# A change to a kernel

A Trainium2 kernel in raw Bass. Each change is traced through the code before it is run; then its result is given, and at the end why.

## The inputs

From the reference program:

~~~python
kernel_name = 'mk_seq_postln_d1_jaxref_r4_f7f307'
_drawn_inputs = setup_inputs
def setup_inputs(seed: int=0):
    np.random.seed(seed)
    _w = jnp.asarray
    def _L0_attn_setup():
        import jax, jax.numpy as jnp
        import numpy as np
        N_HEAD = 16
        key = jax.random.key(seed)
        k1, k2, k3, k4, k5 = jax.random.split(key, 5)
        B, T, C = (8, 512, 256)
        hs = C // N_HEAD
        return {'ids': jax.random.normal(k1, (B, T, C), dtype=jnp.float32), 'qkv_w': jax.random.normal(k2, (3 * hs, C), dtype=jnp.float32) * C ** (-0.5), 'qkv_b': jax.random.normal(k3, (3 * hs,), dtype=jnp.float32) * 0.02, 'proj_w': jax.random.normal(k4, (C, C), dtype=jnp.float32) * C ** (-0.5), 'proj_b': jax.random.normal(k5, (C,), dtype=jnp.float32) * 0.02}
    _L0_attn_in = _L0_attn_setup()
    def _L0_ffn_setup():
        import jax, jax.numpy as jnp
        import numpy as np
        H_DIM, E_DIM = (256, 128)
        N_SHARED, N_ROUTED, TOP_K = (2, 16, 4)
        B, S = (4, 512)
        key = jax.random.key(seed)
        ks = jax.random.split(key, 6)
        sc = 1.0 / np.sqrt(H_DIM)
        ec = 1.0 / np.sqrt(E_DIM)
        return {'x': jax.random.normal(ks[0], (B, S, H_DIM), dtype=jnp.float32), 'shared_up': jax.random.uniform(ks[1], (N_SHARED, E_DIM, H_DIM), jnp.float32, -sc, sc), 'shared_down': jax.random.uniform(ks[2], (N_SHARED, H_DIM, E_DIM), jnp.float32, -ec, ec), 'routed_up': jax.random.uniform(ks[3], (N_ROUTED, E_DIM, H_DIM), jnp.float32, -sc, sc), 'routed_down': jax.random.uniform(ks[4], (N_ROUTED, H_DIM, E_DIM), jnp.float32, -ec, ec), 'router_w': jax.random.uniform(ks[5], (N_ROUTED, H_DIM), jnp.float32, -sc, sc)}
    _L0_ffn_in = _L0_ffn_setup()
    _d = {'L0_attn_ids': _L0_attn_in['ids'], 'L0_attn_qkv_w': _L0_attn_in['qkv_w'], 'L0_attn_qkv_b': _L0_attn_in['qkv_b'], 'L0_attn_proj_w': _L0_attn_in['proj_w'], 'L0_attn_proj_b': _L0_attn_in['proj_b'], 'L0_ffn_shared_up': _L0_ffn_in['shared_up'], 'L0_ffn_shared_down': _L0_ffn_in['shared_down'], 'L0_ffn_routed_up': _L0_ffn_in['routed_up'], 'L0_ffn_routed_down': _L0_ffn_in['routed_down'], 'L0_ffn_router_w': _L0_ffn_in['router_w']}
    _x0 = _d['L0_attn_ids']
    _d['L0_attn_ids'] = jax.random.normal(jax.random.fold_in(jax.random.key(seed), 1), (4, 2048, 256), dtype=_x0.dtype)
    del _x0
    return _d
def setup_inputs(seed=0):
    import zlib
    import numpy as np
    out = dict(_drawn_inputs(seed))
    spreads = {}
    factors = {'L0_attn_proj_b': 200.0}
    for name, (base, spread) in spreads.items():
        noise = np.random.default_rng([zlib.crc32(name.encode()), seed]).standard_normal(out[name].shape)
        drawn = base * np.exp(spread * noise) if base else spread * noise
        out[name] = jnp.asarray(drawn.astype(out[name].dtype))
    for name, factor in factors.items():
        out[name] = (out[name] * factor).astype(out[name].dtype)
    return out
~~~

## The kernel

This version passes the check below. Parts that the changes do not touch are left out, as marked.

~~~python
from contextlib import ExitStack
import concourse.bass as bass
from concourse import mybir
ALU = mybir.AluOpType
ACT = mybir.ActivationFunctionType
AX = mybir.AxisListType
F32 = mybir.dt.float32
F32R = mybir.dt.float32r
P = 128
# ... lines 10 to 15 stand in the diff
T = 512
NCH = T // P
NT = B * SEQ // T
TPB = SEQ // T
LAG = 3
NUP = 3
RING = 6
GRP = 4
NG = NRT // GRP
PAD = 8 - TOPK
WCH = 3
EPS = 1e-5
EULER = 2.718281828459045
def build(nc, x, xt, qkv_wt, qkv_b, proj_wt, proj_b, up_t, down_t, router_t, out):
    ctx = ExitStack()
    with ctx:
        def sb(name, shape, dt=F32):
            return ctx.enter_context(nc.sbuf_tensor(name, shape, dt))
        def bank(name):
            return ctx.enter_context(nc.psum_tensor(name, [P, 512], F32))
        def sem(name):
            return ctx.enter_context(nc.semaphore(name))
        up_hi, up_lo = (sb(n, [P, NE, KH, P], F32R) for n in ("up_hi", "up_lo"))
# ... lines 39 to 48 stand in the diff
        x1_tok = sb("x1_tok", [P, 2, NCH, C])
# ... lines 50 to 68 stand in the diff
        expd = sb("expd", [P, NCH, NRT])
        lmax, lsum, linv = sb("lmax", [P, NCH]), sb("lsum", [P, NCH]), sb("linv", [P, NCH])
        probs = sb("probs", [P, NCH, NRT + PAD])
        top8 = sb("top8", [P, NCH, 8])
        chosen = sb("chosen", [P, NCH, 8])
        unchosen = sb("unchosen", [P, NCH, NRT + PAD])
        gate_tok = sb("gate_tok", [P, NCH, NRT])
        bearer = sb("bearer", [P, 1])
        gate_t = sb("gate_t", [NRT, T])
        gate_dram = nc.dram_tensor("gate_dram", [NRT, T], F32).ap()
# ... lines 79 to 107 stand in the diff
            def __init__(self, n):
                self.stats = sb(f"{n}_stats", [P, NCH, 6])
                self.sums = sb(f"{n}_sums", [P, NCH, 2])
                self.apart = sb(f"{n}_apart", [P, NCH])
                self.within = sb(f"{n}_within", [P, NCH])
# ... lines 113 to 116 left out
                self.summed = sem(f"{n}_summed")
                self.stat_done = sem(f"{n}_stat_done")
                self.sums_done = sem(f"{n}_sums_done")
                self.apart_done = sem(f"{n}_apart_done")
                self.within_done = sem(f"{n}_within_done")
                self.between_done = sem(f"{n}_between_done")
                self.var_done = sem(f"{n}_var_done")
                self.rstd_done = sem(f"{n}_rstd_done")
                self.shift_done = sem(f"{n}_shift_done")
                self.done = sem(f"{n}_done")
        ln1, ln2 = Norm("ln1"), Norm("ln2")
        exp_done = sem("exp_done")
        x_v = x.rearrange("(n c p) f -> n p c f", p=P, c=NCH)
        out_v = out.rearrange("(n c p) f -> n p c f", p=P, c=NCH)
        tokens = [slice(c * P, (c + 1) * P) for c in range(NCH)]
        halves = tokens
        def wait(eng, s, count):
            if not isinstance(count, int) or count > 0:
                eng.wait_ge(s, count)
        def two_halves(ps):
            return ps[:, :].rearrange("p (c f) -> p c f", c=2)
        block = ctx.enter_context(nc.Block())
        @block.sync
        def _(sp):
# ... lines 141 to 154 stand in the diff
                             up_t[:, es]).then_inc(w_in[c], 16)
                sp.dma_start(stage[:, at + n:at + 2 * n].rearrange("p (r f) -> p r f", r=WCH),
                             down_t[:, es]).then_inc(w_in[c], 16)
            def load_xt(p):
                wait(sp, qkv_ps, p)
                sp.dma_start(x_t[:, :, :], xt[p]).then_inc(xt_in, 16)
            def load_x(p):
                wait(sp, ln1.summed, 2 * p)
# ... lines 163 to 169 stand in the diff
                wait(sp, gatet_done, p + 1)
                sp.dma_start(gate_dram[:, :], gate_t[:, :]).then_inc(gate_out, 16)
                sp.wait_ge(gate_out, 16 * (p + 1))
                for g in range(NG):
                    wait(sp, gated, NRT * (p - 1) + GRP * (g + 1))
                    src = gate_dram[g * GRP:(g + 1) * GRP, :].rearrange("r t -> (r t)").partition_broadcast(P)
                    sp.dma_start(gates[:, g * GRP:(g + 1) * GRP, :].rearrange("p r t -> p (r t)"), src)\
# ... lines 177 to 183 stand in the diff
            spread_gates(1)
            with sp.Fori(2, NT - 1) as i:
                load_xt(i + 1)
                store(i - 2)
                load_x(i + 1)
                spread_gates(i)
            store(NT - 3)
# ... lines 191 to 213 stand in the diff
            def exps(p):
                wait(pool, shift_done, p + 1)
                pool.tensor_tensor(expd[:, :, :].rearrange("p c e -> p (c e)"), euler[:, :],
                                   shifted[:, :, :].rearrange("p c e -> p (c e)"), ALU.pow).then_inc(exp_done, 1)
            for p in (0, 1):
                rstd(ln1, p)
                exps(p)
            with pool.Fori(2, NT) as i:
                rstd(ln2, i - 2)
                rstd(ln1, i)
                exps(i)
            rstd(ln2, NT - 2)
# ... lines 226 to 237 stand in the diff
                    act.activation(x1t_hi[:, par, h, :], ps[:, :], ACT.Copy).then_inc(x1hi_done, 1)
            def front_gate(p):
                wait(act, gatet_ps, p + 1)
                wait(act, gate_out, 16 * p)
# ... lines 242 to 266 stand in the diff
                        high(t, u - 1)
                    elif not first:
# ... lines 269 to 290 stand in the diff
                at = (c % 2) * 2 * n
                es = slice(c * WCH, (c + 1) * WCH)
                act.activation(up_hi[:, es].rearrange("p r k e -> p (r k e)"), stage[:, at:at + n], ACT.Copy)\
# ... lines 294 to 304 stand in the diff
            tile(0, 0, first=True)
            with act.Fori(1, NT - 1, 2) as i:
                tile(i, 1)
                tile(i + 1, 0)
            tile(NT - 1, 1, last=True)
            high(NT - 1, NE - 1)
            back_acc(NT - 1)
        @block.tensor
        def _(pe):
            def front_qkv(p):
                wait(pe, xt_in, 16 * (p + 1))
                for c in range(NCH):
                    for h in range(KH):
                        mm = pe.matmul(m0[:, c * 3 * HS:(c + 1) * 3 * HS], x_t[:, h, tokens[c]], w_qkv[:, h, :],
# ... lines 319 to 353 stand in the diff
                wait(pe, ln1.done, NCH * (p + 1))
                for h in range(KH):
# ... lines 356 to 380 stand in the diff
                                          ident[:, :])
                mm.then_inc(back_ps, 1)
            def up(t, u, par):
                if u == 0:
                    wait(pe, x1lo_done, KH * (t + 1))
                n = 0
                for h in range(KH):
                    for a, b in ((up_hi, x1t_hi), (up_hi, x1t_lo), (up_lo, x1t_hi)):
                        mm = pe.matmul(up_ps[u % NUP][:, :], a[:, u, h, :], b[:, par, h, :],
                                       start=n == 0, stop=n == 3 * KH - 1)
                        n += 1
                mm.then_inc(up_done, 1)
            def down(t, u):
                wait(pe, lo_done, NE * t + u + 1)
                if u == 0:
                    wait(pe, acc0_out, t)
                    wait(pe, acc1_out, t)
                for h in range(KH):
                    for n, (a, b) in enumerate(((dn_hi, h_hi), (dn_hi, h_lo), (dn_lo, h_hi))):
                        mm = pe.matmul(acc[h][:, :], a[:, u, halves[h]], b[:, u % RING, :],
                                       start=u == 0 and n == 0, stop=u == NE - 1 and n == 2)
                    if u == NE - 1 and h == 0:
                        mm.then_inc(acc0_done, 1)
                mm.then_inc(down_done, 1)
# ... lines 405 to 420 stand in the diff
                            front_qkt(p)
                        if u == 2:
# ... lines 423 to 454 stand in the diff
                tile(i, 1)
                tile(i + 1, 0)
# ... lines 457 to 463 stand in the diff
                for i in range(2):
                    dve.tensor_tensor(pre_ln[:, 2 * i:2 * i + 2, :], two_halves(ps[i]), res[:, 2 * i:2 * i + 2, :],
                                      ALU.add).then_inc(ln.summed, 1)
                for c in range(NCH):
                    if c % 2 == 0:
                        wait(dve, ln.summed, 2 * n + c // 2 + 1)
                    dve.bn_stats(ln.stats[:, c, :], pre_ln[:, c, :]).then_inc(ln.stat_done, 1)
                wait(dve, ln.stat_done, NCH * (n + 1))
                dve.tensor_tensor(ln.sums[:, :, :], ln.stats[:, :, 1:3], ln.stats[:, :, 4:6], ALU.add)\
                    .then_inc(ln.sums_done, 1)
                dve.tensor_tensor(ln.apart[:, :], ln.stats[:, :, 1], ln.stats[:, :, 4], ALU.subtract)\
                    .then_inc(ln.apart_done, 1)
                wait(dve, ln.sums_done, n + 1)
                dve.tensor_scalar(ln.within[:, :], ln.sums[:, :, 1], 1.0 / C, EPS, ALU.mult, ALU.add)\
                    .then_inc(ln.within_done, 1)
                wait(dve, ln.apart_done, n + 1)
                dve.scalar_tensor_tensor(out=ln.between[:, :], in0=ln.apart[:, :], scalar=0.25, in1=ln.apart[:, :],
                                         op0=ALU.mult, op1=ALU.mult).then_inc(ln.between_done, 1)
                wait(dve, ln.within_done, n + 1)
                wait(dve, ln.between_done, n + 1)
                dve.tensor_tensor(ln.var[:, :], ln.within[:, :], ln.between[:, :], ALU.add).then_inc(ln.var_done, 1)
            def normalise(ln, n, dst):
                wait(dve, ln.rstd_done, n + 1)
                dve.scalar_tensor_tensor(out=ln.shift[:, :], in0=ln.sums[:, :, 0], scalar=-0.5, in1=ln.rstd[:, :],
                                         op0=ALU.mult, op1=ALU.mult).then_inc(ln.shift_done, 1)
                wait(dve, ln.shift_done, n + 1)
                for c in range(NCH):
                    dve.tensor_scalar(dst[:, c, :], pre_ln[:, c, :], ln.rstd[:, c:c + 1], ln.shift[:, c:c + 1],
# ... lines 492 to 503 stand in the diff
                wait(dve, kept, p)
                wait(dve, ot_ps, p)
                if even:
                    dve.tensor_scalar(state[:, 0, :], state[:, NCH, :], keep[:, 0:1], None, ALU.mult)\
                        .then_inc(state_done, 1)
                else:
                    dve.tensor_copy(state[:, 0, :], state[:, NCH, :]).then_inc(state_done, 1)
                for c in range(NCH):
# ... lines 512 to 517 stand in the diff
                    dve.tensor_copy(keep[:, 0:1], keep[:, 1:2]).then_inc(kept, 1)
            def front_mask(p):
                wait(dve, scores_ps, p + 1)
                dve.tensor_tensor(scores[:, :, :], m1[:, :].rearrange("p (c t) -> p c t", c=NCH),
                                  causal[:, :].unsqueeze(1).to_broadcast([P, NCH, P]), ALU.mult).then_inc(masked, 1)
            def front_norm(p):
                wait(dve, proj_ps, p + 1)
                wait(dve, x_in, 16 * (p + 1))
                wait(dve, ln2.done, NCH * (p - 1))
                norm(ln1, p, (m0, m2), x_tok)
            def front_x1lo(p, par):
                for h, ps in enumerate((m0, m2)):
                    wait(dve, x1hi_done, KH * p + h + 1)
                    dve.tensor_tensor(x1t_lo[:, par, h, :], ps[:, :], x1t_hi[:, par, h, :].bitcast(F32), ALU.subtract)\
# ... lines 532 to 542 stand in the diff
                wait(dve, lsum_done, p + 1)
                dve.reciprocal(linv[:, :], lsum[:, :]).then_inc(linv_done, 1)
                wait(dve, linv_done, p + 1)
                dve.tensor_tensor(probs[:, :, 0:NRT], expd[:, :, :],
                                  linv[:, :].unsqueeze(2).to_broadcast([P, NCH, NRT]), ALU.mult).then_inc(probs_done, 1)
                wait(dve, probs_done, p + 1)
                dve.memset(bearer[:, :], 0.0)
                for c in range(NCH):
                    dve.max(top8[:, c, :], probs[:, c, 0:NRT]).then_inc(top_done, 1)
                wait(dve, top_done, NCH * (p + 1))
                dve.tensor_copy(chosen[:, :, 0:TOPK], top8[:, :, 0:TOPK]).then_inc(chosen_done, 1)
                wait(dve, chosen_done, p + 1)
                dve.memset(bearer[:, :], 0.0)
                for c in range(NCH):
                    dve.match_replace(unchosen[:, c, :], chosen[:, c, :], probs[:, c, :], 0.0).then_inc(repl_done, 1)
                wait(dve, repl_done, NCH * (p + 1))
                dve.tensor_tensor(gate_tok[:, :, :], probs[:, :, 0:NRT], unchosen[:, :, 0:NRT], ALU.subtract)\
# ... lines 560 to 578 stand in the diff
                    if u > 0:
                        low(t, u - 1)
                    elif not first:
                        low(t - 1, NE - 1)
                    if u >= NSH:
# ... lines 584 to 620 stand in the diff
                at = (c % 2) * 2 * n
# ... lines 622 to 641 stand in the diff
            normalise(ln1, 0, x1_tok[:, 0])
            front_x1lo(0, 0)
            split(2)
            router_shift(0)
            split(3)
            router_gate(0)
            for c in range(4, NE // WCH):
                split(c)
            tile(0, 0, first=True)
            with dve.Fori(1, NT - 1, 2) as i:
                tile(i, 1)
                tile(i + 1, 0)
            tile(NT - 1, 1, last=True)
            low(NT - 1, NE - 1)
            back_acc(NT - 1)
            back_norm(NT - 1, 1, last=True)
            back_out(NT - 1)
def kernel(L0_attn_ids, L0_attn_qkv_w, L0_attn_qkv_b, L0_attn_proj_w, L0_attn_proj_b, L0_ffn_shared_up,
# ... lines 660 to 663 left out
    def halved(w):
        return np.asarray(w).reshape(-1, KH, P).transpose(2, 1, 0)
    x = np.asarray(L0_attn_ids).reshape(B * SEQ, C)
    up = np.concatenate([np.asarray(L0_ffn_shared_up), np.asarray(L0_ffn_routed_up)])
    down = np.concatenate([np.asarray(L0_ffn_shared_down), np.asarray(L0_ffn_routed_down)])
    arrays = {
        "x": x,
        "xt": x.reshape(NT, T, KH, P).transpose(0, 3, 2, 1),
        "qkv_wt": halved(L0_attn_qkv_w),
        "qkv_b": np.asarray(L0_attn_qkv_b),
        "proj_wt": np.asarray(L0_attn_proj_w).reshape(C, HEADS, HS).transpose(2, 1, 0),
        "proj_b": np.asarray(L0_attn_proj_b),
        "up_t": up.reshape(NE, P, KH, P).transpose(3, 0, 2, 1),
        "down_t": down.transpose(2, 0, 1),
        "router_t": halved(L0_ffn_router_w),
# ... lines 679 to 682 left out
    out = nc.dram_tensor("out", (B * SEQ, C), F32, kind="ExternalOutput").ap()
    build(nc, *args, out)
    got = run_bass_kernel_spmd(nc, [arrays], core_ids=[0])
    return got.results[0]["out"].reshape(B, SEQ, C)
~~~

## The check

Each version is built for the chip and then run in the instruction-level simulator with its race detector on. The run must end, and the outputs must be finite and agree with the reference within bounds. A version can fail by a data race, a semaphore race, a deadlock, NaN or inf, wrong values, a read of memory that it has not written, or a refusal by the build. The simulator fills memory that was never written with NaN and refuses most reads of bytes that still belong to an earlier tile. The race detector takes semaphore waits and drains, with what follows from them, as order. Queue order serves between TensorE's matmuls and transposes, except in the row-tile case below; on another engine it does not order a compute instruction's write after an earlier compute instruction's read, whatever the distance. It also counts as data races, when nothing orders them, two engines on one PSUM bank and 32-partition quadrant, reads included; two matmuls from different row tiles of one tiling mode into one bank and quadrant; and two Pool instructions in which different Q7 cores both read or both write the same 16 partitions, the cores being counted from each operand's start partition. A wait on an engine's compute instruction covers its earlier compute instructions. Most reads of SBUF or PSUM bytes last written under another tensor's name are refused, padding included.

## Change 1, to the kernel above

~~~diff
--- before.py
+++ after.py
@@ -10,6 +10,8 @@
 B, SEQ, C = 4, 2048, 256
 HS = 16
 HEADS = C // HS
+QD = 32
+NQ = P // QD
 NSH, NRT, TOPK = 2, 16, 4
 NE = NSH + NRT
 KH = C // P
@@ -39,10 +41,9 @@
         dn_hi, dn_lo = (sb(n, [P, NE, C], F32R) for n in ("dn_hi", "dn_lo"))
         gates = sb("gates", [P, NRT, T])
         stage = gates[:, :, :].rearrange("p r t -> p (r t)")
-        w_heads = stage[0:HS, 4 * WCH * C:4 * WCH * C + HEADS * C].rearrange("d (n f) -> d n f", n=HEADS)
+        w_heads = stage[:, 4 * WCH * C:4 * WCH * C + HEADS * C].rearrange("d (n f) -> d n f", n=HEADS)
         x1t_hi, x1t_lo = (sb(n, [P, 2, KH, T], F32R) for n in ("x1t_hi", "x1t_lo"))
         h_gelu = sb("h_gelu", [P, NUP, T])
-        h_gated = sb("h_gated", [P, NUP, T])
         h_hi, h_lo = (sb(n, [P, RING, T], F32R) for n in ("h_hi", "h_lo"))
         x_tok = sb("x_tok", [P, NCH, C])
         x_t = sb("x_t", [P, KH, T])
@@ -50,19 +51,23 @@
         pre_ln = sb("pre_ln", [P, NCH, C])
         y_t = sb("y_t", [P, KH, T])
         out_tok = sb("out_tok", [P, NCH, C])
+        w_rout = out_tok[:, 0, 0:KH * NRT].rearrange("p (k e) -> p k e", k=KH)
         w_qkv = sb("w_qkv", [P, KH, 3 * HS])
         b_qkv = sb("b_qkv", [P, 3 * HS])
-        qkv = sb("qkv", [P, NCH, 3 * HS])
-        q_t, k_t = sb("q_t", [HS, T]), sb("k_t", [HS, T])
+        qkv = sb("qkv", [P, 3, NCH, NQ, QD])
+        q_t = sb("q_t", [HS + 1, T])
+        q_st, k_st = sb("q_st", [P, T], F32R), sb("k_st", [P, T], F32R)
+        o_st, w_st = sb("o_st", [P, T], F32R), sb("w_st", [P, C], F32R)
+        w_proj = sb("w_proj", [P, C])
         scores = sb("scores", [P, NCH, P])
         causal = sb("causal", [P, P])
         ident = sb("ident", [P, P])
         state = sb("state", [HS, NCH + 1, HS])
+        state_rep = sb("state_rep", [HS + 1, NCH, NQ, QD])
         keep = sb("keep", [HS, 2])
-        o_t = sb("o_t", [HS + 1, T])
-        w_proj = sb("w_proj", [HS + 1, C])
-        w_rout = sb("w_rout", [P, KH, NRT])
-        rt_hi, rt_lo = (sb(n, [P, KH, NRT], F32R) for n in ("rt_hi", "rt_lo"))
+        rt_st = sb("rt_st", [P, KH, P], F32R)
+        lg_t = sb("lg_t", [2 * QD, T])
+        logits = sb("logits", [P, NCH, NRT])
         euler = sb("euler", [P, NCH * NRT])
         mhalf = sb("mhalf", [P, NCH])
         shifted = sb("shifted", [P, NCH, NRT])
@@ -79,29 +84,35 @@
         acc = [bank(f"acc{h}") for h in range(KH)]
         up_ps = [bank(f"up_ps{i}") for i in range(NUP)]
         m0, m1, m2 = (bank(f"m{i}") for i in range(3))
-        xt_in, x_in, small_in = sem("xt_in"), sem("x_in"), sem("small_in")
+        xt_in, x_in, small_in, heads_in = sem("xt_in"), sem("x_in"), sem("small_in"), sem("heads_in")
         w_in = [sem(f"w_in{c}") for c in range(NE // WCH)]
         gate_out = sem("gate_out")
         gate_in = [sem(f"gate_in{g}") for g in range(NG)]
-        stored = sem("stored")
-        consts, w_hi_done, w_lo_done, wproj_done = sem("consts"), sem("w_hi_done"), sem("w_lo_done"), sem("wproj_done")
+        out_dma = sem("out_dma")
+        CONSTS = 16
+        consts, w_hi_done, w_lo_done = sem("consts"), sem("w_hi_done"), sem("w_lo_done")
+        wsum_done = sem("wsum_done")
         up_done = sem("up_done")
         down_done = sem("down_done")
         acc0_done = sem("acc0_done")
         qkv_ps, qkt_ps, ds_ps, scores_ps = sem("qkv_ps"), sem("qkt_ps"), sem("ds_ps"), sem("scores_ps")
-        ot_ps, proj_ps, x1t_ps, logits_ps = sem("ot_ps"), sem("proj_ps"), sem("x1t_ps"), sem("logits_ps")
+        ot_ps, proj_ps, x1t_ps = sem("ot_ps"), sem("proj_ps"), sem("x1t_ps")
+        lgt_ps, logits_ps = sem("lgt_ps"), sem("logits_ps")
         gatet_ps, back_ps = sem("gatet_ps"), sem("back_ps")
         gelu_done = sem("gelu_done")
         hi_done = sem("hi_done")
-        qt_done, acc0_out, ot_done, gatet_done = sem("qt_done"), sem("acc0_out"), sem("ot_done"), sem("gatet_done")
+        qhi_done, khi_done, ohi_done = sem("qhi_done"), sem("khi_done"), sem("ohi_done")
+        acc0_out, gatet_done, lgt_done = sem("acc0_out"), sem("gatet_done"), sem("lgt_done")
         x1hi_done = sem("x1hi_done")
         gated = sem("gated")
         lo_done = sem("lo_done")
-        qkv_done, kt_done, masked, acc1_out = sem("qkv_done"), sem("kt_done"), sem("masked"), sem("acc1_out")
+        qkv_done = sem("qkv_done")
+        qk_split, o_split = sem("qk_split"), sem("o_split")
+        masked, acc1_out, rep_done = sem("masked"), sem("acc1_out"), sem("rep_done")
         kept = sem("kept")
         state_done = sem("state_done")
         x1lo_done = sem("x1lo_done")
-        lmax_done, shift_done, lsum_done, linv_done = sem("lmax_done"), sem("shift_done"), sem("lsum_done"), sem("linv_done")
+        logits_done, lmax_done, shift_done, lsum_done, linv_done = sem("logits_done"), sem("lmax_done"), sem("shift_done"), sem("lsum_done"), sem("linv_done")
         probs_done, chosen_done, gate_done = sem("probs_done"), sem("chosen_done"), sem("gate_done")
         top_done, repl_done = sem("top_done"), sem("repl_done")
         class Norm:
@@ -141,14 +152,17 @@
             sp.dma_start(x_t[:, :, :], xt[0]).then_inc(xt_in, 16)
             sp.dma_start(w_qkv[:, :, :], qkv_wt).then_inc(small_in, 16)
             sp.dma_start(b_qkv[:, :], qkv_b.partition_broadcast(P)).then_inc(small_in, 16)
-            sp.dma_start(w_heads, proj_wt).then_inc(small_in, 16)
-            sp.dma_start(w_proj[HS:HS + 1, :], proj_b.rearrange("(a f) -> a f", a=1)).then_inc(small_in, 16)
-            sp.dma_start(w_rout[:, :, :], router_t).then_inc(small_in, 16)
+            sp.wait_ge(consts, 1)
+            for k in range(NQ):
+                sp.dma_start(w_heads[k * QD:k * QD + HS], proj_wt).then_inc(heads_in, 16)
+                sp.dma_start(w_heads[k * QD + HS:k * QD + HS + 1, 0, :], proj_b.rearrange("(a f) -> a f", a=1))\
+                    .then_inc(heads_in, 16)
+            sp.dma_start(w_rout, router_t).then_inc(out_dma, 16)
             sp.dma_start(x_tok[:, :, :], x_v[0]).then_inc(x_in, 16)
             n = WCH * C
             for c in range(NE // WCH):
                 if c >= 2:
-                    sp.wait_ge(w_lo_done, 1 + 2 * (c - 1))
+                    sp.wait_ge(w_lo_done, 3 + 2 * (c - 1))
                 at = (c % 2) * 2 * n
                 es = slice(c * WCH, (c + 1) * WCH)
                 sp.dma_start(stage[:, at:at + n].rearrange("p (r k e) -> p r k e", r=WCH, k=KH),
@@ -163,7 +177,7 @@
                 sp.dma_start(x_tok[:, :, :], x_v[p]).then_inc(x_in, 16)
             def store(q):
                 wait(sp, ln2.done, NCH * (q + 1))
-                sp.dma_start(out_v[q], out_tok[:, :, :]).then_inc(stored, 16)
+                sp.dma_start(out_v[q], out_tok[:, :, :]).then_inc(out_dma, 16)
             def spread_gates(p):
                 for g in range(NG):
                     wait(sp, gate_in[g], 16 * p)
@@ -177,7 +191,7 @@
                         .then_inc(gate_in[g], 16)
             load_xt(1)
             load_x(1)
-            sp.wait_ge(w_lo_done, 1 + 2 * (NE // WCH))
+            sp.wait_ge(w_lo_done, 3 + 2 * (NE // WCH))
             spread_gates(0)
             load_xt(2)
             load_x(2)
@@ -191,23 +205,25 @@
             spread_gates(NT - 1)
             store(NT - 2)
             store(NT - 1)
-            sp.wait_ge(stored, 16 * NT)
+            sp.wait_ge(out_dma, 16 * (NT + 1))
         @block.gpsimd
         def _(pool):
-            pool.memset(ident[:, :], 0.0).then_inc(consts, 1)
-            pool.memset(causal[:, :], 1.0).then_inc(consts, 1)
-            pool.memset(euler[:, :], EULER).then_inc(consts, 1)
-            pool.memset(mhalf[:, :], -0.5).then_inc(consts, 1)
-            pool.memset(probs[:, :, :], -1.0).then_inc(consts, 1)
-            pool.memset(chosen[:, :, :], -1.0).then_inc(consts, 1)
-            pool.memset(o_t[:, :], 1.0).then_inc(consts, 1)
-            pool.memset(keep[:, :], 0.0).then_inc(consts, 1)
-            pool.memset(state[:, :, :], 0.0).then_inc(consts, 1)
-            pool.wait_ge(consts, 9)
+            pool.memset(w_heads, 0.0).then_inc(consts, 1)
+            for buf, value in ((ident[:, :], 0.0), (causal[:, :], 1.0), (euler[:, :], EULER), (mhalf[:, :], -0.5),
+                               (probs[:, :, :], -1.0), (chosen[:, :, :], -1.0), (keep[:, :], 0.0),
+                               (state[:, :, :], 0.0), (qkv[:, :, :, :, :], 0.0), (state_rep[:, :, :, :], 0.0)):
+                pool.memset(buf, value).then_inc(consts, 1)
+            pool.memset(rt_st[:, :, :].bitcast(mybir.dt.uint32), 0).then_inc(consts, 1)
+            pool.wait_ge(consts, 12)
+            pool.memset(qkv[:, 0, :, :, HS:HS + 1], 1.0).then_inc(consts, 1)
             pool.affine_select(out=ident[:, :], in_=ident[:, :], compare_op=ALU.not_equal, fill=1.0,
                                base=0, pattern=[[-1, P]], channel_multiplier=1).then_inc(consts, 1)
             pool.affine_select(out=causal[:, :], in_=causal[:, :], compare_op=ALU.is_ge, fill=0.0,
                                base=0, pattern=[[1, P]], channel_multiplier=-1).then_inc(consts, 1)
+            ones_at = state_rep[:, :, :, :].rearrange("p c k j -> p (c k) j")
+            pool.affine_select(out=ones_at, in_=ones_at, compare_op=ALU.not_equal, fill=1.0,
+                               base=-HS * (2 * QD + 1), pattern=[[0, NCH * NQ], [1, QD]],
+                               channel_multiplier=2 * QD).then_inc(consts, 1)
             def rstd(ln, n):
                 wait(pool, ln.var_done, n + 1)
                 pool.tensor_tensor(ln.rstd[:, :], ln.var[:, :], mhalf[:, :], ALU.pow).then_inc(ln.rstd_done, 1)
@@ -226,12 +242,16 @@
             rstd(ln2, NT - 1)
         @block.scalar
         def _(act):
-            def front_q(p):
+            def front_qk(p):
                 wait(act, qkt_ps, p + 1)
-                act.activation(q_t[:, :], m1[0:HS, :], ACT.Copy).then_inc(qt_done, 1)
+                act.activation(q_st[:, :], m1[:, :], ACT.Copy).then_inc(qhi_done, 1)
+                act.activation(k_st[:, :], m2[:, :], ACT.Copy).then_inc(khi_done, 1)
             def front_o(p):
                 wait(act, ot_ps, p + 1)
-                act.activation(o_t[0:HS, :], m1[0:HS, :], ACT.Copy).then_inc(ot_done, 1)
+                act.activation(o_st[:, :], m1[:, :], ACT.Copy).then_inc(ohi_done, 1)
+            def front_lgt(p):
+                wait(act, lgt_ps, p + 1)
+                act.activation(lg_t[:, :], m1[0:2 * QD, :], ACT.Copy).then_inc(lgt_done, 1)
             def front_x1(p, par):
                 wait(act, x1t_ps, p + 1)
                 for h, ps in enumerate((m0, m2)):
@@ -242,25 +262,15 @@
                 act.activation(gate_t[:, :], m1[0:NRT, :], ACT.Copy).then_inc(gatet_done, 1)
             def back_acc(q):
                 wait(act, acc0_done, q + 1)
-                wait(act, back_ps, q)
                 act.activation(y_t[:, 0, :], acc[0][:, :], ACT.Copy).then_inc(acc0_out, 1)
             def high(t, u):
                 g = NE * t + u
                 if u < NSH:
                     wait(act, gelu_done, g + 1)
-                    src = h_gelu
                 else:
                     wait(act, gated, NRT * t + u - NSH + 1)
-                    src = h_gated
                 wait(act, down_done, g + 1 - RING)
-                act.activation(h_hi[:, u % RING, :], src[:, u % NUP, :], ACT.Copy).then_inc(hi_done, 1)
-            def gelu_free(t, u):
-                if u < 0:
-                    t, u = t - 1, u + NE
-                if u < NSH:
-                    wait(act, lo_done, NE * t + u + 1)
-                else:
-                    wait(act, gated, NRT * t + u - NSH + 1)
+                act.activation(h_hi[:, u % RING, :], h_gelu[:, u % NUP, :], ACT.Copy).then_inc(hi_done, 1)
             def tile(t, par, first=False, last=False):
                 for u in range(NE):
                     if u > 0:
@@ -269,22 +279,25 @@
                         high(t - 1, NE - 1)
                     wait(act, up_done, NE * t + u + 1)
                     if not (first and u < NUP):
-                        gelu_free(t, u - NUP)
+                        wait(act, lo_done, NE * t + u + 1 - NUP)
                     act.activation(h_gelu[:, u % NUP, :], up_ps[u % NUP][:, :], ACT.Gelu).then_inc(gelu_done, 1)
                     if u == LAG - 1 and not first:
                         back_acc(t - 1)
                     if not last:
                         if u == 1:
-                            front_q(t + 1)
-                        if u == 5:
+                            front_qk(t + 1)
+                        if u == 4:
                             front_o(t + 1)
-                        if u == 10:
+                        if u == 8:
                             front_x1(t + 1, 1 - par)
-                        if u == 15:
+                        if u == 9:
+                            front_lgt(t + 1)
+                        if u == 16:
                             front_gate(t + 1)
-            act.wait_ge(small_in, 80)
-            act.activation(rt_hi[:, :, :], w_rout[:, :, :], ACT.Copy).then_inc(w_hi_done, 1)
-            front_q(0)
+            act.wait_ge(out_dma, 16)
+            act.wait_ge(consts, CONSTS)
+            act.activation(rt_st[:, :, 0:NRT], w_rout, ACT.Copy).then_inc(w_hi_done, 1)
+            front_qk(0)
             n = WCH * C
             def split(c):
                 act.wait_ge(w_in[c], 32)
@@ -294,11 +307,13 @@
                     .then_inc(w_hi_done, 1)
                 act.activation(dn_hi[:, es].rearrange("p r f -> p (r f)"), stage[:, at + n:at + 2 * n], ACT.Copy)\
                     .then_inc(w_hi_done, 1)
-            act.wait_ge(consts, 11)
+            act.wait_ge(wsum_done, 1)
+            act.activation(w_st[:, :], w_proj[:, :], ACT.Copy).then_inc(w_hi_done, 1)
             front_o(0)
             for c in range(2):
                 split(c)
             front_x1(0, 0)
+            front_lgt(0)
             for c in range(2, NE // WCH):
                 split(c)
             front_gate(0)
@@ -319,35 +334,36 @@
                                        start=h == 0, stop=h == KH - 1)
                 mm.then_inc(qkv_ps, 1)
             def front_qkt(p):
-                wait(pe, qkv_done, p + 1)
+                wait(pe, qkv_done, 3 * (p + 1))
                 wait(pe, gatet_done, p)
                 for c in range(NCH):
-                    pe.transpose(m1[0:HS, tokens[c]], qkv[:, c, 0:HS], ident[:, :])
-                    mm = pe.transpose(m2[0:HS, tokens[c]], qkv[:, c, HS:2 * HS], ident[:, :])
+                    pe.transpose(m1[:, tokens[c]], qkv[:, 0, c].rearrange("p k j -> p (k j)"), ident[:, :])
+                    mm = pe.transpose(m2[:, tokens[c]], qkv[:, 1, c].rearrange("p k j -> p (k j)"), ident[:, :])
                 mm.then_inc(qkt_ps, 1)
             def front_ds(p):
                 for c in range(NCH):
-                    mm = pe.matmul(m0[0:HS, c * HS:(c + 1) * HS], qkv[:, c, HS:2 * HS], qkv[:, c, 2 * HS:3 * HS],
+                    mm = pe.matmul(m0[0:HS, c * HS:(c + 1) * HS], qkv[:, 1, c, 0, 0:HS], qkv[:, 2, c, 0, 0:HS],
                                    start=True, stop=True)
                 mm.then_inc(ds_ps, 1)
             def front_scores(p):
-                wait(pe, qt_done, p + 1)
-                wait(pe, kt_done, p + 1)
-                for c in range(NCH):
-                    mm = pe.matmul(m1[:, tokens[c]], k_t[:, tokens[c]], q_t[:, tokens[c]], start=True, stop=True)
+                wait(pe, qk_split, 4 * (p + 1))
+                for c in range(NCH):
+                    mm = pe.matmul(m1[:, tokens[c]], k_st[:, tokens[c]], q_st[:, tokens[c]], start=True, stop=True)
                 mm.then_inc(scores_ps, 1)
             def front_out(p):
                 wait(pe, masked, p + 1)
-                wait(pe, state_done, (NCH + 1) * (p + 1))
-                for c in range(NCH):
-                    pe.matmul(m1[0:HS, tokens[c]], qkv[:, c, 2 * HS:3 * HS], scores[:, c, :], start=True, stop=False)
-                    mm = pe.matmul(m1[0:HS, tokens[c]], state[:, c, :], q_t[:, tokens[c]], start=False, stop=True)
+                wait(pe, rep_done, p + 1)
+                for c in range(NCH):
+                    pe.matmul(m1[:, tokens[c]], qkv[:, 2, c].rearrange("p k j -> p (k j)"), scores[:, c, :],
+                              start=True, stop=False)
+                    mm = pe.matmul(m1[:, tokens[c]], state_rep[:, c].rearrange("p k j -> p (k j)"), q_t[:, tokens[c]],
+                                   start=False, stop=True)
                 mm.then_inc(ot_ps, 1)
             def front_proj(p):
-                wait(pe, ot_done, p + 1)
+                wait(pe, o_split, p + 1)
                 wait(pe, ln2.summed, 2 * (p - 1))
                 for c in range(NCH):
-                    mm = pe.matmul(two_halves((m0, m2)[c // 2])[:, c % 2, :], o_t[:, tokens[c]], w_proj[:, :],
+                    mm = pe.matmul(two_halves((m0, m2)[c // 2])[:, c % 2, :], o_st[:, tokens[c]], w_st[:, :],
                                    start=True, stop=True)
                 mm.then_inc(proj_ps, 1)
             def front_x1t(p, par):
@@ -356,25 +372,28 @@
                     for c in range(NCH):
                         mm = pe.transpose((m0, m2)[h][:, tokens[c]], x1_tok[:, par, c, halves[h]], ident[:, :])
                 mm.then_inc(x1t_ps, 1)
-            def front_logits(p, par):
+            def front_lgt(p, par):
                 wait(pe, x1lo_done, KH * (p + 1))
-                for c in range(NCH):
-                    n = 0
-                    for h in range(KH):
-                        for a, b in ((x1t_hi, rt_hi), (x1t_hi, rt_lo), (x1t_lo, rt_hi)):
-                            mm = pe.matmul(m1[:, c * NRT:(c + 1) * NRT], a[:, par, h, tokens[c]], b[:, h, :],
-                                           start=n == 0, stop=n == 3 * KH - 1)
-                            n += 1
+                for h in range(KH):
+                    for n, b in enumerate((x1t_hi, x1t_lo)):
+                        mm = pe.matmul(m1[:, :], rt_st[:, h, :], b[:, par, h, :], start=h + n == 0, stop=h + n == KH)
+                mm.then_inc(lgt_ps, 1)
+            def front_logits(p):
+                wait(pe, lgt_done, p + 1)
+                for c in range(NCH):
+                    mm = pe.transpose(m1[:, c * 2 * QD:(c + 1) * 2 * QD], lg_t[:, tokens[c]],
+                                      ident[0:2 * QD, 0:2 * QD])
                 mm.then_inc(logits_ps, 1)
             def front_gatet(p):
                 wait(pe, gate_done, p + 1)
                 for c in range(NCH):
                     mm = pe.transpose(m1[0:NRT, tokens[c]], gate_tok[:, c, :], ident[:, :])
                 mm.then_inc(gatet_ps, 1)
-            def back(q):
+            def back(q, last=False):
                 wait(pe, acc0_out, q + 1)
                 wait(pe, acc1_out, q + 1)
-                wait(pe, ln2.summed, 2 * q)
+                if last:
+                    pe.wait_ge(ln2.summed, 2 * q)
                 for c in range(NCH):
                     for h in range(KH):
                         mm = pe.transpose(two_halves((m0, m2)[c // 2])[:, c % 2, halves[h]], y_t[:, h, tokens[c]],
@@ -405,16 +424,12 @@
             def tile(t, par, first=False, last=False):
                 for u in range(NE):
                     if first and u % WCH == 0:
-                        pe.wait_ge(w_lo_done, 1 + 2 * (u // WCH + 1))
+                        pe.wait_ge(w_lo_done, 3 + 2 * (u // WCH + 1))
                     if not (first and u < NUP):
                         wait(pe, gelu_done, NE * t + u + 1 - NUP)
                     up(t, u, par)
-                    if u == 4 and not first:
-                        if not last:
-                            wait(pe, state_done, (NCH + 1) * (t + 2))
-                        back(t - 1)
+                    p = t + 1
                     if not last:
-                        p = t + 1
                         if u == 0:
                             front_qkv(p)
                         if u == 1:
@@ -423,32 +438,39 @@
                             front_ds(p)
                         if u == 3:
                             front_scores(p)
+                    if u == 3 and not first:
+                        if not last:
+                            wait(pe, state_done, (NCH + 1) * (p + 1))
+                        back(t - 1)
+                    if not last:
+                        if u == 4:
+                            front_out(p)
                         if u == 5:
-                            front_out(p)
-                        if u == 7:
                             front_proj(p)
+                        if u == 8:
+                            front_x1t(p, 1 - par)
+                        if u == 9:
+                            front_lgt(p, 1 - par)
                         if u == 10:
-                            front_x1t(p, 1 - par)
-                        if u == 12:
-                            front_logits(p, 1 - par)
-                        if u == 15:
+                            front_logits(p)
+                        if u == 16:
                             front_gatet(p)
                     if u >= LAG:
                         down(t, u - LAG)
                     elif not first:
                         down(t - 1, NE + u - LAG)
-            pe.wait_ge(small_in, 80)
-            pe.wait_ge(consts, 11)
+            pe.wait_ge(small_in, 32)
+            pe.wait_ge(consts, CONSTS)
             front_qkv(0)
             front_qkt(0)
             front_ds(0)
             front_scores(0)
             front_out(0)
-            pe.wait_ge(wproj_done, 1)
+            pe.wait_ge(w_lo_done, 3)
             front_proj(0)
             front_x1t(0, 0)
-            pe.wait_ge(w_lo_done, 1)
-            front_logits(0, 0)
+            front_lgt(0, 0)
+            front_logits(0)
             front_gatet(0)
             tile(0, 0, first=True)
             with pe.Fori(1, NT - 1, 2) as i:
@@ -457,7 +479,7 @@
             tile(NT - 1, 1, last=True)
             for u in range(NE - LAG, NE):
                 down(NT - 1, u)
-            back(NT - 1)
+            back(NT - 1, last=True)
         @block.vector
         def _(dve):
             def norm(ln, n, ps, res):
@@ -492,12 +514,26 @@
                                       ALU.mult, ALU.add).then_inc(ln.done, 1)
             def front_qkv(p):
                 wait(dve, qkv_ps, p + 1)
-                dve.tensor_tensor(qkv[:, :, :], m0[:, 0:NCH * 3 * HS].rearrange("p (c f) -> p c f", c=NCH),
-                                  b_qkv[:, :].unsqueeze(1).to_broadcast([P, NCH, 3 * HS]), ALU.add)\
-                    .then_inc(qkv_done, 1)
-            def front_k(p):
+                ps = m0[:, 0:NCH * 3 * HS].rearrange("p (c f) -> p c f", c=NCH)
+                for i in range(3):
+                    part = slice(i * HS, (i + 1) * HS)
+                    dve.tensor_tensor(qkv[:, i, :, :, 0:HS],
+                                      ps[:, :, part].unsqueeze(2).to_broadcast([P, NCH, NQ, HS]),
+                                      b_qkv[:, part].unsqueeze(1).unsqueeze(1).to_broadcast([P, NCH, NQ, HS]),
+                                      ALU.add).then_inc(qkv_done, 1)
+            def front_qk(p):
                 wait(dve, qkt_ps, p + 1)
-                dve.tensor_copy(k_t[:, :], m2[0:HS, :]).then_inc(kt_done, 1)
+                dve.tensor_copy(q_t[:, :], m1[0:HS + 1, :]).then_inc(qk_split, 1)
+                wait(dve, qhi_done, p + 1)
+                lo_part(q_st, m1, 2 * QD, P).then_inc(qk_split, 1)
+                wait(dve, khi_done, p + 1)
+                lo_part(k_st, m2, QD, 2 * QD).then_inc(qk_split, 1)
+                lo_part(k_st, m2, 3 * QD, P).then_inc(qk_split, 1)
+            def lo_part(st, src, a, b):
+                return dve.tensor_tensor(st[a:b, :], src[a:b, :], st[a:b, :].bitcast(F32), ALU.subtract)
+            def front_o(p):
+                wait(dve, ohi_done, p + 1)
+                lo_part(o_st, m1, 2 * QD, P).then_inc(o_split, 1)
             def front_state(p, even):
                 wait(dve, ds_ps, p + 1)
                 wait(dve, state_done, (NCH + 1) * p)
@@ -512,6 +548,9 @@
                     wait(dve, state_done, (NCH + 1) * p + c + 1)
                     dve.tensor_tensor(state[:, c + 1, :], m0[0:HS, c * HS:(c + 1) * HS], state[:, c, :], ALU.add)\
                         .then_inc(state_done, 1)
+                wait(dve, state_done, (NCH + 1) * (p + 1))
+                dve.tensor_copy(state_rep[0:HS, :, :, 0:HS],
+                                state[:, 0:NCH, :].unsqueeze(2).to_broadcast([HS, NCH, NQ, HS])).then_inc(rep_done, 1)
                 if even:
                     dve.tensor_scalar(keep[:, 1:2], keep[:, 0:1], -1.0, 1.0, ALU.mult, ALU.add).then_inc(kept, 1)
                 else:
@@ -532,11 +571,14 @@
                         .then_inc(x1lo_done, 1)
             def router_shift(p):
                 wait(dve, logits_ps, p + 1)
-                ps = m1[:, 0:NCH * NRT].rearrange("p (c e) -> p c e", c=NCH)
-                dve.tensor_reduce(lmax[:, :], ps, AX.X, ALU.max).then_inc(lmax_done, 1)
+                ps = m1[:, 0:NCH * 2 * QD].rearrange("p (c k j) -> p c j k", c=NCH, k=2)
+                dve.tensor_reduce(logits[:, :, :], ps[:, :, 0:NRT, :], AX.X, ALU.add).then_inc(logits_done, 1)
+                wait(dve, logits_done, p + 1)
+                dve.tensor_reduce(lmax[:, :], logits[:, :, :], AX.X, ALU.max).then_inc(lmax_done, 1)
                 wait(dve, lmax_done, p + 1)
-                dve.tensor_tensor(shifted[:, :, :], ps, lmax[:, :].unsqueeze(2).to_broadcast([P, NCH, NRT]),
-                                  ALU.subtract).then_inc(shift_done, 1)
+                dve.tensor_tensor(shifted[:, :, :], logits[:, :, :],
+                                  lmax[:, :].unsqueeze(2).to_broadcast([P, NCH, NRT]), ALU.subtract)\
+                    .then_inc(shift_done, 1)
             def router_gate(p):
                 wait(dve, exp_done, p + 1)
                 dve.tensor_reduce(lsum[:, :], expd[:, :, :], AX.X, ALU.add).then_inc(lsum_done, 1)
@@ -560,19 +602,17 @@
                     .then_inc(gate_done, 1)
             def back_acc(q):
                 wait(dve, down_done, NE * (q + 1))
-                wait(dve, back_ps, q)
                 dve.tensor_copy(y_t[:, 1, :], acc[1][:, :]).then_inc(acc1_out, 1)
             def back_norm(q, par, last=False):
                 wait(dve, back_ps, q + 1)
                 wait(dve, ln1.done, NCH * (q + 2) if not last else NCH * NT)
                 norm(ln2, q, (m0, m2), x1_tok[:, par])
             def back_out(q):
-                wait(dve, stored, 16 * q)
+                wait(dve, out_dma, 16 * (q + 1))
                 normalise(ln2, q, out_tok)
             def low(t, u):
                 wait(dve, hi_done, NE * t + u + 1)
-                src = h_gelu if u < NSH else h_gated
-                dve.tensor_tensor(h_lo[:, u % RING, :], src[:, u % NUP, :], h_hi[:, u % RING, :].bitcast(F32),
+                dve.tensor_tensor(h_lo[:, u % RING, :], h_gelu[:, u % NUP, :], h_hi[:, u % RING, :].bitcast(F32),
                                        ALU.subtract).then_inc(lo_done, 1)
             def tile(t, par, first=False, last=False):
                 for u in range(NE):
@@ -584,37 +624,40 @@
                         r = u - NSH
                         if r % GRP == 0:
                             wait(dve, gate_in[r // GRP], 16 * (t + 1))
-                        if r == 0:
-                            wait(dve, lo_done, NE * t)
                         wait(dve, gelu_done, NE * t + u + 1)
-                        dve.tensor_tensor(h_gated[:, u % NUP, :], h_gelu[:, u % NUP, :], gates[:, r, :], ALU.mult)\
+                        dve.tensor_tensor(h_gelu[:, u % NUP, :], h_gelu[:, u % NUP, :], gates[:, r, :], ALU.mult)\
                             .then_inc(gated, 1)
+                    p = t + 1
                     if not last:
-                        p = t + 1
                         if u == 0:
                             front_qkv(p)
                         if u == 1:
-                            front_k(p)
+                            front_qk(p)
                         if u == 2:
                             front_state(p, even=par == 1)
-                    if u == 2 and not first:
-                        back_acc(t - 1)
-                    if u == 4 and not first:
-                        back_norm(t - 1, 1 - par, last)
-                    if u == 6 and not first:
-                        back_out(t - 1)
-                    if not last:
                         if u == 3:
                             front_mask(p)
-                        if u == 7:
+                    if not first:
+                        if u == 2:
+                            back_acc(t - 1)
+                        if u == 3:
+                            back_norm(t - 1, 1 - par, last)
+                        if u == 4:
+                            if not last:
+                                front_o(p)
+                            back_out(t - 1)
+                    elif u == 4:
+                        front_o(p)
+                    if not last:
+                        if u == 5:
                             front_norm(p)
+                        if u == 6:
+                            normalise(ln1, p, x1_tok[:, 1 - par])
                         if u == 8:
-                            normalise(ln1, p, x1_tok[:, 1 - par])
+                            front_x1lo(p, 1 - par)
                         if u == 10:
-                            front_x1lo(p, 1 - par)
-                        if u == 12:
                             router_shift(p)
-                        if u == 13:
+                        if u == 15:
                             router_gate(p)
             n = WCH * C
             def split(c):
@@ -622,20 +665,24 @@
                 es = slice(c * WCH, (c + 1) * WCH)
                 for k, (hi, lo, axes) in enumerate(((up_hi, up_lo, "p r k e -> p (r k e)"),
                                                     (dn_hi, dn_lo, "p r f -> p (r f)"))):
-                    dve.wait_ge(w_hi_done, 1 + 2 * c + k + 1)
+                    dve.wait_ge(w_hi_done, 2 + 2 * c + k + 1)
                     dve.tensor_tensor(lo[:, es].rearrange(axes), stage[:, at + k * n:at + (k + 1) * n],
                                       hi[:, es].rearrange(axes).bitcast(F32), ALU.subtract).then_inc(w_lo_done, 1)
-            dve.wait_ge(small_in, 80)
+            dve.wait_ge(small_in, 32)
+            dve.wait_ge(consts, CONSTS)
+            front_qkv(0)
             dve.wait_ge(w_hi_done, 1)
-            dve.tensor_tensor(rt_lo[:, :, :], w_rout[:, :, :], rt_hi[:, :, :].bitcast(F32), ALU.subtract)\
+            dve.tensor_tensor(rt_st[:, :, QD:QD + NRT], w_rout, rt_st[:, :, 0:NRT].bitcast(F32), ALU.subtract)\
                 .then_inc(w_lo_done, 1)
-            dve.tensor_reduce(w_proj[0:HS, :], w_heads.rearrange("d n f -> d f n"), AX.X, ALU.add)\
-                .then_inc(wproj_done, 1)
-            dve.wait_ge(consts, 11)
-            front_qkv(0)
-            front_k(0)
+            front_qk(0)
             front_state(0, even=True)
             front_mask(0)
+            dve.wait_ge(heads_in, 2 * 16 * NQ)
+            dve.tensor_reduce(w_proj[:, :], w_heads.rearrange("d n f -> d f n"), AX.X, ALU.add).then_inc(wsum_done, 1)
+            dve.wait_ge(w_hi_done, 2)
+            lo_part(w_st, w_proj, QD, 2 * QD).then_inc(w_lo_done, 1)
+            lo_part(w_st, w_proj, 3 * QD, P).then_inc(w_lo_done, 1)
+            front_o(0)
             split(0)
             front_norm(0)
             split(1)
~~~

### Trace

1. The hunks, in order.
 - Constants: QD=32, NQ=4.
 - Buffers: `w_heads` covers 128 partitions, `h_gated` is gone, `w_rout` is a view of `out_tok`, and `qkv` becomes [P,3,4,4,32]. New: `q_st`, `k_st`, `o_st`, `w_st`, `state_rep`, `rt_st`, `lg_t`, `logits`.
 - Semaphores: `heads_in`, `out_dma`, `wsum_done`, `qhi_done`, `khi_done`, `ohi_done`, `qk_split`, `o_split`, `lgt_done`, `rep_done` and others; CONSTS=16.
 - SP: eight head DMAs, the `w_rout` load, shifted `w_lo_done` counts.
 - Pool: memsets and a third `affine_select`.
 - ACT: `front_qk`, `front_o`, `front_lgt`; gating in place in `h_gelu`.
 - PE: stacked transposes, scores, projection and router; new u slots.
 - DVE: replicated qkv, `front_qk`, `lo_part`, `state_rep`, router sum, new slots and prologue.

2. Space, per partition. Up and down weights 73728; gates 32768 (106496); x1t 16384 (122880); h_gelu 6144 (129024); h_hi and h_lo 24576 (153600); x_tok, x_t, x1_tok 16384 (169984); pre_ln, y_t, out_tok 12288 (182272); w_qkv, b_qkv 576 (182848); qkv 6144 (188992); q_t 2048 and three stacks 6144 (197184); w_st, w_proj 2048 (199232); scores, causal, ident 3072 (202304); state, state_rep, keep 2376 (204680); rt_st, lg_t 3072 (207752); router pieces through `bearer` 2244 (209996); gate_t 2048 (212044). Each Norm has at least 192 printed bytes of stats, sums and vectors plus left-out lines; at six 16-byte vectors it is 224, giving 212492. About 208 KiB is about 212,800, so it fits by about 300 bytes, and 32-byte rounding of the small tensors adds roughly 300. Tight, with a few lines unseen.

3. Pool counts. `w_heads` is 1, the list of ten reaches 11, `rt_st` 12: `pool.wait_ge(consts, 12)` fits. The ones in `qkv` make 13, `ident` 14, `causal` 15, `state_rep` 16 = CONSTS. The select value is -1040 + 64p + j; on p 0..16 and j 0..31 it is zero only at p=16, j=16. All in-place selects follow the wait.

4. Head weights. `sp.wait_ge(consts, 1)` orders the DMAs after the zeroing. Rows 32k..32k+15 receive weights, and row 32k+16 of head 0 receives the bias. Eight DMAs give 128 = `2 * 16 * NQ`. The view ends at element 3072+4096=7168, inside 8192, clear of the split stages in 0..3071.

5. Does reuse of `out_tok` clobber `w_rout`? ACT waits `out_dma` 16 and DVE reads after `w_hi_done` 1. `back_out(q)` waits 16(q+1), so store(q) cannot add early. DVE's own read of `w_rout` increments `w_lo_done`; PE waits 3 before the projection, and DVE waits `proj_ps`, before any overwrite. The final count 16·(8192·… /512 tiles: NT=16)+16 = 272 matches sixteen stores and one load.

6. Stack algebra. q has hi in rows 0–63 and lo in 64–127; k alternates hi, lo, hi, lo by quadrant. The 128-row product is hi·hi + hi·lo + lo·hi + lo·lo. Row 16 of each block is 1 in q and 0 in k, adding nothing. `state_rep` gives 1 in output row 16, which carries the bias through `w_st`. The router stack gives logits rows 0–15 and 32–47, summed over k. Values agree.

7. Operand shapes. The qkv add has three free dims per operand, within the three 3-D patterns of `tensor_tensor` that the Trainium skill describes. Each takes at most one PSUM input. `lo_part` inputs begin at the same partition, 32, 64 or 96.

8. Prologue progress. DVE does `front_qkv(0)`, then needs `w_hi_done` 1, which ACT gives from `out_dma` and `consts` alone. PE stops at `w_lo_done` 3; DVE supplies it after `wsum_done` and ACT's `w_st`. `front_o(0)` on ACT precedes `split(0)`, as on DVE. SP's c=2 load needs 5, which is `split(0)` complete. ACT's `front_lgt(0)` needs only `x1lo_done` through PE, met before DVE's `split(2)`. No cycle appears.

9. Who touches m1 after the transposes? PE fills all four quadrants of m1 and increments `qkt_ps`. ACT then runs `wait(act, qkt_ps, p + 1)` and `act.activation(q_st[:, :], m1[:, :], ACT.Copy).then_inc(qhi_done, 1)`, reading partitions 0–127. DVE runs `wait(dve, qkt_ps, p + 1)` and `dve.tensor_copy(q_t[:, :], m1[0:HS + 1, :]).then_inc(qk_split, 1)`, reading partitions 0–16 of the same bank. DVE's `wait(dve, qhi_done, p + 1)` stands after that copy, not before it.

10. Could some other wait order the pair? At p=0, ACT's preceding waits are `out_dma`, `consts`, `qkt_ps`; none depends on DVE's copy. DVE's preceding waits are `small_in`, `consts`, `qkv_ps`, `w_hi_done` 1 and `qkt_ps`; the `rt_st` activation that gives 1 comes before the m1 read on ACT, so it does not cover it. In a middle tile, t=5, u=1: `low(5, 0)` waits `hi_done` 91, from `high(5, 0)`, which ACT issues before `front_qk`. ACT's `lo_done` wait is 90+2-3=89, from work older than DVE's copy. Neither way is an edge.

11. Consequence. Both are reads, but the Trainium skill's PSUM page says ScalarE-read with VectorE-read on one bank and quadrant raises a collision, and the check counts such reads as a data race. Bank m1, quadrant 0 is shared. The previous code read m1 on ACT and m2 on DVE here, so the pairing is new.

12. Remaining places, briefly. The q lo part waits `qhi_done`; k lo parts wait `khi_done`; DVE on m1 beside ACT on m2 uses different banks. `front_o` waits `ohi_done`. `front_scores` waits `qk_split` 4(p+1), covering both readers of m1. `front_logits` waits `lgt_done`, and `front_gatet` waits `gate_done`, after the logits reduce. In-place gating follows `gelu_done`; the next Gelu in that slot waits `lo_done`, after ACT's `high`. `back` drops its `ln2.summed` wait, but `front_proj` of the preceding tile already made PE wait for 2(p-1), and the last tile keeps it. `y_t` rewrites in `back_acc` follow PE's transposes through `proj_ps` and `x1t_ps` chains.

13. Weighing. The space fit is narrow, a lesser risk of refusal. The unordered ACT and DVE reads of m1 quadrant 0 occur already at p=0 and on every tile, with no closing wait. The forecast is a data race by PSUM bank conflict.

Verdict before the run: it fails with a data race (chance of passing: 5 in 100).

### Result

The version failed with a data race.

~~~text
PsumBankConflict: PSUM bank conflict (core 0): Activation READ(m1) and the earlier DVE READ(m1) both use PSUM bank 6, partitions 0-31, and nothing orders them: the earlier instruction is DVE instruction #5 and engine Activation is only synchronized with DVE instructions through #3.
Prior Instruction I-2415 : DVE TensorCopy wait:S[qkt_ps]>=1 out=[dt.float32@q_t_set:[[512, 17], [1, 512]]] in=[dt.float32@m1_set:[[512, 17], [1, 512]]]  update:S[qk_split]++1
Current Instruction I-253 : ACT Activation wait:S[qkt_ps]>=1 out=[dt.float32r@q_st_set:[[512, 128], [1, 512]]] in=[dt.float32@m1_set:[[512, 128], [1, 512]], 0, 1, 0] func=ActivationFunctionType.Copy  update:S[qhi_done]++1
~~~

## Trying a fix

Step 9 found it: DVE instruction #5 is the `q_t` copy and the Activation read is the `q_st` copy, both on `m1` (bank 6, partitions 0-31) behind `qkt_ps` alone. The existing `qhi_done` wait must precede the DVE copy.

~~~diff
--- before.py
+++ after.py
@@ -524,6 +524,6 @@
             def front_qk(p):
                 wait(dve, qkt_ps, p + 1)
+                wait(dve, qhi_done, p + 1)
                 dve.tensor_copy(q_t[:, :], m1[0:HS + 1, :]).then_inc(qk_split, 1)
-                wait(dve, qhi_done, p + 1)
                 lo_part(q_st, m1, 2 * QD, P).then_inc(qk_split, 1)
                 wait(dve, khi_done, p + 1)
~~~

Both DVE reads of `m1` now follow the ACT read through `qhi_done`, on every tile. ACT then reads only `m2`, another bank. `qk_split` still rises by four per tile, no space is added, and ACT's copy needs nothing from the DVE copy, so no cycle arises. The race ended the run early, so a later race or a wrong value could have been hidden; the counts and other bank handovers recounted so far hold. Chance of passing: 87 in 100.

The patched version passed the check.

The pass confirms that the swap removes the reported race and that it hid no second failure under this check; the patched version was not run on a chip. It cures the fault and keeps the whole change, giving up only the overlap of the `q_st` and `q_t` copies. "ACT then reads only `m2`" holds only within `front_qk`: later ACT also reads the `up_ps` banks, and `m1` again in `front_o`, after PE's `qk_split` wait. "Must precede" is too strong: the two reads need an order, and ACT waiting for the `q_t` copy through `qk_split` before its own read would give one too.

## Why change 1 failed

The deciding rule is that two engines may not be on one PSUM bank and 32-partition quadrant without an order, reads against reads included. It comes from the stated check. Before the change no wait was needed here: ACT read `m1` and DVE read `m2`, so the banks differed.

The Trainium skill's PSUM page measured ScalarE-read with VectorE-read on one bank and quadrant raising `PSUM_COLLISION`, mostly with wrong data, so overlapping reads would harm a chip too (not run).

The trace in hindsight. The forecast of the trace was right; steps 9 to 11 decided it.

Step 1 is false in listing the in-place gating under ACT: DVE runs the `tensor_tensor` that gates `h_gelu`, and ACT only reads the result in `high`.

Step 2 is false in "at least 192 printed bytes": the printed `stats`, `sums`, `apart` and `within` are 96+32+16+16 = 160. Its 224 per Norm rests on left-out lines.

Step 6 is false in "Row 16 of each block is 1 in q": in the blocks at 64 and 96, `lo_part` leaves 1-1 = 0. The zeros in k keep its conclusion intact.

Step 12 is false for the last `y_t` rewrites, `back_acc(NT - 1)`: the last tile has no projection or `x1` transposes, so no `proj_ps` or `x1t_ps` wait follows `back(NT - 2)`. The waits on `acc0_done` and `down_done`, given by later PE instructions, order them.

The simulator reached instructions and the patched version passed with the same buffers, so step 2's doubt about space is settled.

To carry over. When a change makes a second engine access a PSUM bank that another engine also accesses, check that waits, directly or through a chain, order the two accesses, either one first, whenever they share a 32-partition quadrant, reads against reads included. A common wait on the same PE signal orders neither against the other.
